# A change to a kernel

A Trainium2 kernel in raw Bass. Each change is traced through the code before it is run; then its result is given, and at the end why.

## The inputs

From the reference program:

~~~python
kernel_name = 'mk_gnn_preln_d2_gnn_r32_e39a25'
~~~

The reference program's inputs, by name, type and shape:

~~~text
x: float32 [3125, 128]
src: int32 [103125]
dst: int32 [103125]
edge_attr_64: float32 [103125, 64]
L0_gnn_W1: float32 [128, 256]
L0_gnn_a_src1: float32 [256]
L0_gnn_a_dst1: float32 [256]
L0_gnn_b1: float32 [256]
L0_gnn_W2: float32 [256, 128]
L0_gnn_a_src2: float32 [128]
L0_gnn_a_dst2: float32 [128]
L0_gnn_b2: float32 [128]
L1_gnn_W: float32 [128, 128]
L1_gnn_att_src: float32 [128]
L1_gnn_att_dst: float32 [128]
L1_gnn_bias: float32 [128]
L1_gnn_We: float32 [64, 128]
L1_gnn_be: float32 [128]
~~~

## The kernel

This version passes the check below. Parts that the changes do not touch are left out, as marked.

~~~python
from collections import namedtuple
from contextlib import ExitStack
import concourse.bass as bass
from concourse import mybir
def gat_stack_kernel(nc, x, edges, apart, W1, a_src1, a_dst1, b1, W2, a_src2, a_dst2, b2,
                     W3, a_src3, a_dst3, b3, out):
    fp32, bf16 = mybir.dt.float32, mybir.dt.bfloat16
    i32, u8, fp8 = mybir.dt.int32, mybir.dt.uint8, mybir.dt.float8e3
    ALU, ACT, AX = mybir.AluOpType, mybir.ActivationFunctionType, mybir.AxisListType
    MAX_OVER_PARTITIONS = bass.bass_isa.ReduceOp.max
    N, D = x.shape
    E = edges.shape[0]
# ... lines 13 to 15 left out
    T = N // P
# ... lines 17 to 30 left out
    NC = T // CT
    CD = CT * P
    CW = CD // WQ
    RING = 8
# ... lines 35 to 43 left out
    LARGEST = 3.4028234663852886e38
# ... lines 45 to 60 left out
    with ctx:
# ... lines 62 to 72 left out
        scratch = sb("scratch", [128, SCRATCH])
# ... lines 74 to 133 left out
        r_src = [sb(f"r_src{i}", [P, T]) for i in range(2)]
# ... lines 135 to 143 left out
        ga = [gathered[:, :, :].rearrange("p g e -> p (g e)").bitcast(fp32)[:, i * CD:(i + 1) * CD] for i in range(2)]
# ... lines 145 to 169 left out
        slot = [ring[s % RING if s < T - 1 else RING] for s in range(T)]
# ... lines 171 to 292 left out
        prod_done = sem("prod_done")
        over_done = sem("over_done")
        rowmax_ok = sem("rowmax_ok")
        first_max = sem("first_max")
# ... lines 297 to 307 left out
        careful_extg = sem("careful_extg")
        careful_scal = sem("careful_scal")
        kappa_one = sem("kappa_one")
        arrived = sem("arrived")
        x_again = sem("x_again")
        y_ready = sem("y_ready")
        careful_y = sem("careful_y")
        out_done = sem("out_done")
        rest_in = sem("rest_in")
        rest_e = sem("rest_e")
        rest_mx = sem("rest_mx")
        rest_p = sem("rest_p")
        rest_pe = sem("rest_pe")
        Steps = namedtuple("Steps", "top_done top_T top_max m_lin rows_ready pe_done raw_ready raw_used z_lin rz_ready "
                                    "x_ready ln_lin ln_stats ln_pool ln_ready g_ready feat_T feat_sb h1_ps h1_half "
                                    "h1_rest h1_sb new_ps new_sb res_lin")
        F = Steps(*(sem(name) for name in Steps._fields))
        K = Steps(*(sem("careful_" + name) for name in Steps._fields))
        N_WEIGHTS, N_CONSTS, KEY_STEPS = 15, 8, 9
        LAYERS = 3
        Q = LAYERS * NC
        AHEAD = 2
        PASS_AHEAD = 6
        EARLY_TILES = 15
        LATE = 20
        FEATS = tuple((t, min(t + 4, T)) for t in range(0, T, 4))
        OWN = ((), (15, 18, 20, 22), (1, 4, 7, 10, 13, 15, 18, 20, 22), (1, 5, 9, 13, 16, 19, 22), (0, 2, 4, 7, 10, 12, 14, 16, 18, 20, 22))
        KEYS_TILE = 4
        FEAT_AT = tuple(KEYS_TILE + 2 + r for r in range(len(FEATS)))
        EXT_AT = FEAT_AT[-1] + 3
        OVER_AT = EXT_AT + 2
        EXPS_AT = OVER_AT + 1
        SECOND = 0
        EARLY_AT, EARLY_TO = EXPS_AT + 4, NT - 4
        EARLY = {t: [] for t in range(NT)}
        for n_ in range(T + SECOND):
            EARLY[EARLY_AT + n_ * (EARLY_TO - EARLY_AT) // (T + SECOND)].append((n_ // T, n_ % T))
        MOVE_AT = max(t for t in range(NT) if any(q == 0 for q, s in EARLY[t])) + 1
        def slot_left(p):
            last = T + p - RING - (1 if p < RING else 0)
            return 1 + max(t for t in EARLY if divmod(last, T) in EARLY[t])
        AHEAD_OF_LAYERS = {t: [p for p in range(SECOND, SECOND + PASS_AHEAD) if p not in OWN[1] and t == slot_left(p)]
                           for t in range(NT + 1)}
        B2_AT = (4, 8, 10, 14, 16)
        ODD = tuple(range(3, T, 2))
        MORE = (0, 6, 12, 18, 22)
        TURN_MORE = (20, 22)
        At = namedtuple("At", "tops chain kappa z stats pool pe act rest_pe rest_act")
        CAREFUL = (At(1, (3, 4, 5, 6), 6, (8, 9, 10), None, (14,), (12, 15, 21), (14, 17, 23), 18, 20),
                   At(1, (3, 4, 5, 6), 6, (8, 9, 10), (13, 14), (14, 19), (18, None, 21), (16, 20, 23), None, None),
                   At(1, (3, 4, 5, 6), 6, (8, 9, 10), None, (14, 17, 20), (None,) * 3, (None,) * 3, None, None))
        FIRST_LAYER = (None,
                       At(14, (15, 15, 16, 16), 16, (17, 17, 18), None, (23,), (21, 23, 27), (23, 25, 29), 25, 27),
                       At(10, (11, 11, 12, 12), 12, (13, 13, 14), None, (20,), (17, 20, 25), (19, 22, 27), 22, 24),
                       At(4, (5, 5, 6, 6), 6, (7, 7, 8), None, (16,), (13, 16, 22), (15, 18, 24), 19, 21))
        USUAL = (At(1, (3, 4, 5, 6), 6, (8, 9, 10), None, (14,), (12, 15, 21), (14, 17, 23), 18, 20),
                 At(1, (2, 2, 3, 3), 4, (4, 4, 4), (9, 9), (11, 15), (15, None, 17), (14, 16, 19), None, None),
                 At(1, (3, 4, 5, 6), 6, (8, 9, 10), None, (14, 17, 20), (None,) * 3, (None,) * 3, None, None))
        BEFORE_LAST = (At(1, (3, 4, 5, 6), 6, (8, 9, 10), None, (14,), (12, 14, 19), (13, 16, 21), 17, 18),
                       At(1, (2, 2, 3, 3), 4, (4, 4, 4), (9, 9), (11, 15), (15, None, 17), (14, 16, 19), None, None))
        TURN = (At(None, (1, 1, 2, 2), 3, (3, 3, 3), None, (11,), (7, 9, 13), (9, 12, 15), 11, 13),
                At(None, (1, 1, 2, 2), 3, (3, 3, 3), (8, 8), (11, 15), (13, None, 15), (13, 14, 16), None, None))
        EXPS = {(0, 0): 1, (1, 0): 2, (1, EARLY_TILES): 3, (1, LATE): 4, (2, 0): 5, (2, EARLY_TILES): 6, (2, LATE): 7}
        EXT_NO = (1, 2, 4)
        LINES = {(0, 0): 1, (1, 0): 2, (1, EARLY_TILES): 3, (2, 0): 4, (2, EARLY_TILES): 5}
        HALVES = ((0, 3), (3, CT))
        def turn(q):
            return q and q % NC == 0
        def spread_tops(q, k0, k1, s0, s1):
            return tuple((s0 + (k - k0) * (s1 - s0) // (k1 - k0), q, k) for k in range(k0, k1))
        AFTER = T
        FIRST_TOPS = (None,
                      spread_tops(0, AHEAD, T, 0, 13) + spread_tops(1, 0, 10, 14, 25) + spread_tops(1, 10, 14, AFTER, AFTER),
                      spread_tops(1, 14, T, 0, 10) + spread_tops(2, 0, 17, 10, 25) + spread_tops(2, 17, 21, AFTER, AFTER),
                      spread_tops(2, 21, T, 0, 4) + spread_tops(3, 0, T, 4, 24) + spread_tops(4, 0, AHEAD, AFTER, AFTER))
        def pool_tiles(q):
            if q < len(OWN):
                return tuple(s for s in range(T) if s not in OWN[q])
            if q < NC:
                return ODD
# ... lines 388 to 394 stand in the diff
            L = (q - 1) // NC
            if q < len(FIRST_LAYER):
                return FIRST_LAYER[q]
            return TURN[L] if turn(q) else BEFORE_LAST[L] if q % NC == NC - 1 and L < 2 else USUAL[L]
        def in_odd(k, q=None):
            if q in (1, 2):
                return k % 2 == 1 and not any(at_ == AFTER and (c, k) == (q, k_) for at_, c, k_ in FIRST_TOPS[q])
            return k >= AHEAD and k % 2 == 1
        LAST_ODD = max(k for k in range(T) if in_odd(k))
        def tops_before_rows(q):
            if q in (2, 3):
                c, k = min((c, k) for at_, c, k in FIRST_TOPS[q - 1] if at_ == AFTER)
                return c * (T + 1) + k
            return q * (T + 1) if q > 1 else 0
        def top_at(q, k):
            if turn(q) and k >= LATE:
                return (21, 21, 22, 22, 23)[k - LATE]
            return (k - AHEAD) * (T - 4) // (T - 1 - AHEAD)
        def join_at(q):
            return top_at(q, T - 1) if turn(q) else top_at(q, T - 1) + 1
        def rows_at(q):
            return 23 if turn(q) else 22
# ... lines 417 to 423 stand in the diff
            return pool_no(q, s) - act_no(q, s)
        def prod_no(q, s):
            return q * T + s - pool_no(q, s)
        def pass_at(q, s):
            if turn(q) and s >= LATE:
                return q * T + 20 + (s - LATE) // 2
            if q and turn(q - 1) and s < PASS_AHEAD:
                return q * T + max(s - PASS_AHEAD, LATE + 2 - T)
            return q * T + s - PASS_AHEAD
        def slot_free(n):
            s = n % T
            return n - RING if s < RING else n - (RING - 1) if s < T - 1 else n - (T - 1)
        block = ctx.enter_context(nc.Block())
        @block.sync
        def _(sp):
            sp.dma_start(sample_i[:, :], apart[0, :, :]).then_inc(edges_in, 16)
            sp.dma_start(w1[:, :], W1).then_inc(weights_in, 16)
            sp.dma_start(w2[:, :, 0:D], W2.rearrange("(k p) f -> p k f", p=128)).then_inc(weights_in, 16)
            sp.dma_start(w3[:, 0:D], W3).then_inc(weights_in, 16)
            for k in range(KH):
                sp.dma_start(b1c[:, k:k + 1], b1[128 * k:128 * (k + 1)].unsqueeze(1)).then_inc(weights_in, 16)
            for i, a in enumerate((a_src1, a_dst1)):
                for k in range(KH):
                    sp.dma_start(av1[:, k, i:i + 1], a[128 * k:128 * (k + 1)].unsqueeze(1)).then_inc(weights_in, 16)
            for v, pair in ((av2, (a_src2, a_dst2)), (av3, (a_src3, a_dst3))):
                for i, a in enumerate(pair):
                    sp.dma_start(v[:, i:i + 1], a.unsqueeze(1)).then_inc(weights_in, 16)
            sp.dma_start(b2r[:, :], b2.unsqueeze(0).broadcast_to([P, D])).then_inc(weights_in, 16)
            sp.dma_start(b3r[:, :], b3.unsqueeze(0).broadcast_to([P, D])).then_inc(weights_in, 16)
            sp.wait_ge(first_in, 16)
            sp.dma_start(xr[:, :, :], x_v).then_inc(x_in, 16)
            sp.wait_ge(gather_in, 16 * (WG - 1))
            sp.wait_ge(x_in, 16)
            sp.dma_start(edge_sb[:, :, :], edges.rearrange("(p k) c -> p k c", p=P)).then_inc(edges_in, 16)
            sp.wait_ge(edges_in, 32)
            def store(c):
                sp.wait_ge(y_ready, c + 1)
                sp.dma_start(out_v[:, c * CT:(c + 1) * CT, :], xr[:, c * CT:(c + 1) * CT, :]).then_inc(out_done, 16)
            def write_lines(L, t0, t1):
                sp.wait_ge(g_done, LINES[L, t0])
                sp.dma_start(g_d[L, t0 * P:t1 * P].rearrange("(t p) -> p t", p=P), g_row[L % 2][:, t0:t1],
                             allow_slow_non_contiguous=True).then_inc(lines_stored, 16)
            def ga_load(q):
                L, c = q // NC, q % NC
                sp.wait_ge(lines_stored, 16 * LINES[L, 0 if L == 0 or c < EARLY_TILES // CT else EARLY_TILES])
                if q > 1:
                    sp.wait_ge(over_done, act_no(q - 1, 0))
                    sp.wait_ge(first_max, max_no(q - 1, 0))
                if q:
                    sp.wait_ge(ga_loaded, 16 * q)
                sp.dma_start(ga[q % 2], g_d[L, c * CD:(c + 1) * CD].unsqueeze(0).broadcast_to([P, CD])
                             ).then_inc(ga_loaded, 16)
            def write_extremes(e):
                sp.wait_ge(ext_ready, e + 1)
                sp.dma_start(ext_d[e, :].rearrange("(p i) -> p i", i=2), ext[:, :]).then_inc(ext_out, 16)
            def spread_extremes(e):
                sp.wait_ge(ext_out, 16 * (e + 1))
                sp.dma_start(ext_rows, ext_d[e, :].unsqueeze(0).broadcast_to([P, 2 * P])).then_inc(ext_in, 16)
            def chunk(q):
                L, c = q // NC, q % NC
                for s in range(T):
                    if s == 0 and q and q < Q - 1 and c < NC - 1:
                        ga_load(q + 1)
                    if c == NC - 1 and L < LAYERS - 1:
                        if s == 1:
                            write_extremes(2 * L + 1)
                        if s == 3:
                            spread_extremes(2 * L + 1)
                        if s == 9:
                            write_lines(L + 1, 0, EARLY_TILES)
                        if s == 16:
                            ga_load(q + 1)
                    if turn(q):
                        if s == LATE:
                            write_extremes(2 * L)
                        if s == T - 1:
                            spread_extremes(2 * L)
                    if L and c == 1 and s == 1:
                        write_lines(L, EARLY_TILES, T)
                    if L == LAYERS - 1 and c and s == 22:
# ... lines 504 to 509 left out
            for q in range(Q):
# ... lines 511 to 544 left out
        def _(pool):
# ... lines 546 to 571 left out
                g.tensor_scalar(r, var, EPS, None, ALU.add).then_inc(S.ln_pool, 1)
                pool.wait_ge(S.ln_pool, n + 1)
                g.tensor_tensor(r, r, half, ALU.pow).then_inc(S.ln_pool, 1)
                g.tensor_scalar(nb, mean, -1.0, None, ALU.mult).then_inc(S.ln_pool, 1)
                pool.wait_ge(S.ln_pool, n + 3)
                g.tensor_tensor(nb, nb, r, ALU.mult).then_inc(S.ln_ready, 1)
            def late_keys():
                hi, lo, dl, ok, tmp, src, dst = (plane[:, 1:WG, :] for plane in (k_hi, k_lo, k_dl, k_ok, k_tmp, src_i, dst_i))
                pool.wait_ge(gather_in, 16 * (WG - 1))
                g.tensor_copy(dl, dst).then_inc(key_lin, 1)
                g.tensor_copy(lo, src).then_inc(key_lin, 1)
                pool.wait_ge(key_lin, 1)
                g.tensor_tensor(dl, dl, win_base[:, 1:WG].unsqueeze(2).broadcast_to([P, WG - 1, SLOTS]),
                                ALU.subtract).then_inc(key_lin, 1)
                pool.wait_ge(key_lin, 2)
                g.tensor_scalar(hi, lo, 1.0 / P, -0.5 + 0.5 / P, ALU.mult, ALU.add).then_inc(key_lin, 1)
                pool.wait_ge(key_lin, 3)
                g.tensor_scalar(ok, dl, float(WQ - 1), 0.0, ALU.min, ALU.max).then_inc(clamp_ok, 1)
                pool.wait_ge(key_lin, 4)
                g.tensor_scalar(hi, hi, MAGIC, 1.0, ALU.add, ALU.mult).then_inc(key_lin, 1)
                pool.wait_ge(key_lin, 5)
                g.tensor_scalar(hi, hi, -MAGIC, 1.0, ALU.add, ALU.mult).then_inc(key_lin, 1)
                pool.wait_ge(key_lin, 6)
                g.tensor_scalar(tmp, hi, -float(P), 0.0, ALU.mult, ALU.add).then_inc(key_lin, 1)
                g.tensor_scalar(hi, hi, float(WQ), 1.0, ALU.mult, ALU.add).then_inc(key_lin, 1)
                pool.wait_ge(key_lin, 7)
                g.tensor_tensor(lo, lo, tmp, ALU.add).then_inc(late_ok, 1)
                pool.wait_ge(key_lin, 8)
                g.tensor_tensor(hi, hi, dl, ALU.add).then_inc(key_lin, 1)
                pool.wait_ge(key_lin, 9)
                pool.wait_ge(inside_ok, 1)
                g.tensor_tensor(hi, hi, ok, ALU.mult).then_inc(late_ok, 1)
            late_keys()
            pool.wait_ge(F.ln_stats, 1)
            norm_scalars(F, mv[:, :, 1], mv[:, :, 0], rstd[:, :], nbias[:, :], neghalf[:, :], 0)
            def normalise_first(r):
                t0, t1 = FEATS[r]
                h, by = hA[:, t0:t1, 0:D], [P, t1 - t0, D]
                g.tensor_tensor(h, xr[:, t0:t1, :], rstd[:, t0:t1].unsqueeze(2).broadcast_to(by), ALU.mult).then_inc(key_lin, 1)
                pool.wait_ge(key_lin, KEY_STEPS + 2 * r + 1)
                g.tensor_tensor(h, h, nbias[:, t0:t1].unsqueeze(2).broadcast_to(by), ALU.add).then_inc(key_lin, 1)
                pool.wait_ge(key_lin, KEY_STEPS + 2 * r + 2)
                g.tensor_scalar(h, h, LARGEST, 0.0, ALU.min, ALU.max).then_inc(g0_ready, 1)
            pool.wait_ge(before_sum, 1)
            pool.wait_ge(F.ln_ready, 1)
            for r in range(len(FEATS)):
                normalise_first(r)
            def scalars(L):
                most, least = extg[L % 2][:, 0:1], extg[L % 2][:, 1:2]
                high, low = wide_ext[L % 2][:, 0:1], wide_ext[L % 2][:, 1:2]
                width, margin = spread[L % 2][:, 0:1], spread[L % 2][:, 1:2]
                n = 5 * L
                pool.wait_ge(extg_ready, L + 1)
                g.tensor_tensor(width, most, least, ALU.add).then_inc(scal_lin, 1)
                g.tensor_scalar(sigma[L % 2][:, :], most, least, (1.0 - SLOPE) / 2, ALU.subtract,
                                ALU.mult).then_inc(scal_lin, 1)
                pool.wait_ge(scal_lin, n + 1)
                g.tensor_scalar(margin, width, 0.5 if L else 0.0, None, ALU.mult).then_inc(scal_lin, 1)
                pool.wait_ge(scal_lin, n + 3)
                g.tensor_scalar(wide_ext[L % 2][:, :], extg[L % 2][:, :], margin, None, ALU.add).then_inc(scal_lin, 1)
                pool.wait_ge(scal_lin, n + 4)
                g.tensor_scalar(tau_a[:, :], low, 0.3, None, ALU.mult).then_inc(scal_lin, 1)
                pool.wait_ge(scal_lin, n + 5)
                g.tensor_scalar(tau[L % 2][:, :], high, -0.7, tau_a[:, :], ALU.mult, ALU.add).then_inc(sig_ready, 1)
            def units(L, t0, t1):
                g.tensor_scalar(a_unit[L % 2][:, t0:t1], ab[L][:, t0:t1, 0], wide_ext[L % 2][:, 1:2], 1.0 / UNIT,
                                ALU.add, ALU.mult).then_inc(unit_ready, 1)
            def cuts(L, t0, t1):
                g.tensor_scalar(b_cut[L % 2][:, t0:t1], ab[L][:, t0:t1, 1], wide_ext[L % 2][:, 1:2], 1.0 - SLOPE,
                                ALU.min, ALU.mult).then_inc(cut_ready, 1)
            def backs(L, t0, t1, n):
                if t0 == 0:
                    pool.wait_ge(sig_ready, L + 1)
                    g.tensor_tensor(shift[L % 2][:, :], sigma[L % 2][:, :], tau[L % 2][:, :], ALU.add).then_inc(back_lin, 1)
                g.tensor_scalar(b_low[L % 2][:, t0:t1], ab[L][:, t0:t1, 1], wide_ext[L % 2][:, 1:2], None, ALU.subtract)
                pool.wait_ge(cut_ready, n + 1)
                g.tensor_tensor(b_rest[:, t0:t1], ab[L][:, t0:t1, 1], b_cut[L % 2][:, t0:t1],
                                ALU.subtract).then_inc(back_lin, 1)
                pool.wait_ge(back_lin, n + 1 + (L + 1))
                g.tensor_scalar(back_of[L % 2][:, t0:t1], b_rest[:, t0:t1], shift[L % 2][:, :], None,
# ... lines 652 to 662 stand in the diff
                    pool.wait_ge(first_max, max_no(q, s) + 1)
                else:
                    pool.wait_ge(rowmax_ok, act_no(q, s) + 1)
                g.tensor_tensor(slot[s], slot[s], C5[:, q % NC, s, :], ALU.mult).then_inc(pool_done, 1)
            def scaled(S, q):
                pool.wait_ge(S.rz_ready, q + 1)
                pool.wait_ge(S.feat_T, min(q, NC))
                g.tensor_tensor(agg, raw[:, :, 0:D], rz[:, :].unsqueeze(2).broadcast_to([P, CT, D]),
                                ALU.mult).then_inc(S.raw_used, 1)
            def post(S, q, part, done):
                L, c = q // NC, q % NC
                xc = xr[:, c * CT:(c + 1) * CT, :]
                if L == 1 and part == 0:
                    scaled(S, q)
                    if S is F:
                        pool.wait_ge(b2_added, (c + 1) * CT)
                    pool.wait_ge(S.raw_used, q + 1)
                    g.tensor_tensor(xc, xc, agg, ALU.add).then_inc(S.x_ready, 1)
                elif L == 1:
                    pool.wait_ge(S.ln_stats, c + 2)
                    pool.wait_ge(S.g_ready, c)
                    norm_scalars(S, mvc[:, :, 1], mvc[:, :, 0], rstd[:, 0:CT], nbias[:, 0:CT], neghalf[:, 0:CT], c * 3 + 3)
                elif part == 0:
                    scaled(S, q)
                elif part == 1:
                    pool.wait_ge(S.raw_used, q + 1)
                    g.tensor_tensor(xc, xc, agg, ALU.add).then_inc(S.res_lin, 1)
                else:
                    pool.wait_ge(S.res_lin, c + 1)
                    g.tensor_tensor(xc, xc, b3r[:, :].unsqueeze(1).broadcast_to([P, CT, D]),
                                    ALU.add).then_inc(done, 1)
            def scale_tiles(L, t0):
                t1 = t0 + CT
                pool.wait_ge(exps_ready, EXPS[L, 0 if L == 0 or t0 < EARLY_TILES else t0])
                if L:
                    pool.wait_ge(F.pe_done, (L * NC - 1) * T + t1)
                else:
                    pool.wait_ge(keys_sb, 2 * WG)
                    pool.wait_ge(h_ones, 1)
                g.tensor_tensor(hB3[:, t0:t1, :], hA[:, t0:t1, :],
                                e_src[L % 2][:, t0:t1].unsqueeze(2).broadcast_to([P, CT, HW]),
                                ALU.mult).then_inc(y_scaled, 1)
            def last_bias():
                xc = xr[:, (NC - 1) * CT:T, :]
                pool.wait_ge(F.g_ready, NC)
                g.tensor_tensor(xc, xc, b3r[:, :].unsqueeze(1).broadcast_to([P, CT, D]), ALU.add).then_inc(b3_added, 1)
            pool.wait_ge(weights_in, 16 * N_WEIGHTS)
            backs(0, 0, T, 0)
            pool.wait_ge(g0_ready, len(FEATS))
            def second_bias(t):
                g.tensor_tensor(xr[:, t, :], xr[:, t, :], b2r[:, :], ALU.add).then_inc(b2_added, 1)
            def chunk(q):
                L, c = q // NC, q % NC
                for s in range(T):
                    if q and s in post_at(q).pool:
                        post(F, q - 1, post_at(q).pool.index(s), y_ready)
                    if c == NC - 1 and L < LAYERS - 1:
                        if s == 11:
                            scalars(L + 1)
                            pool.wait_ge(scal_lin, 5 * (L + 2))
                            cuts(L + 1, 0, EARLY_TILES)
                            units(L + 1, 0, EARLY_TILES)
                            backs(L + 1, 0, EARLY_TILES, 2 * L + 1)
                        if s in (17, 21, 23):
                            scale_tiles(L + 1, (17, 21, 23).index(s) * CT)
                    if turn(q):
                        if s == 3:
                            pool.wait_ge(F.new_sb, q - 1)
                            units(L, EARLY_TILES, LATE)
                        if s == 5:
                            scale_tiles(L, EARLY_TILES)
                        if s == LATE:
                            pool.wait_ge(F.new_sb, q)
                            cuts(L, EARLY_TILES, T)
                            units(L, LATE, T)
                            backs(L, EARLY_TILES, T, 2 * L)
                            scale_tiles(L, LATE)
                    if q == 0 and s % CT == 0:
                        scale_tiles(0, s)
                    if 0 < q < NC and s in B2_AT:
                        second_bias(q * CT + B2_AT.index(s))
                    if q == Q - 1 and s == 22:
                        last_bias()
                    if s in POOL_OF[q]:
# ... lines 747 to 750 left out
            for q in range(Q):
# ... lines 752 to 771 left out
        def _(dve):
# ... lines 773 to 925 left out
            def negative_r(L, t0, t1):
                dve.wait_ge(exps_ready, EXPS[L, t0])
                v.tensor_scalar(r_neg[L % 2][:, t0:t1], r_src[L % 2][:, t0:t1], -1.0, None, ALU.mult).then_inc(rneg_ready, 1)
# ... lines 929 to 1017 left out
            def product(q, s):
# ... lines 1019 to 1021 left out
                if turn(q) and s in FIRST_OWN[q]:
                    dve.wait_ge(exps_ready, EXPS[L, FIRST_OWN[q][s]])
                dve.wait_ge(F.rows_ready, q)
                v.scalar_tensor_tensor(slot[s].rearrange("p (t n) -> p t n", n=P), tiles(ROWU), r_src[L % 2][:, s:s + 1],
                                       C5[:, c, s, :].rearrange("p (t n) -> p t n", n=P),
                                       ALU.max, ALU.mult).then_inc(prod_done, 1)
            def next_top(q, k):
                L = q // NC
                if turn(q) and k in (0, EARLY_TILES, LATE):
# ... lines 1031 to 1038 left out
            def chunk(q):
                L, c = q // NC, q % NC
                for s in range(T):
                    if s not in POOL_OF[q]:
# ... lines 1043 to 1074 left out
                    if turn(q):
# ... lines 1076 to 1086 left out
                elif q < Q - 1:
                    for k in range(AHEAD):
                        next_top(q + 1, k)
            def last_result():
                q = Q - 1
                for part in range(4):
                    fast_maxima(q, part)
                dve.wait_ge(kappa_ready, Q)
                dve.wait_ge(b3_added, 1)
                dve.wait_ge(y_ready, NC - 1)
                for h, (t0, t1) in enumerate(HALVES):
                    z0, z, r, n = zk[:, 0, t0:t1], zk[:, 1, t0:t1], zk[:, 2, t0:t1], 3 * (q + h)
                    scale = kappa[:, (NC - 1) * CT + t0:(NC - 1) * CT + t1]
                    if h == 0:
                        dve.wait_ge(raw_half, Q)
                    else:
                        dve.wait_ge(F.raw_ready, Q)
# ... lines 1104 to 1112 left out
                    dve.wait_ge(F.rz_ready, Q + h)
# ... lines 1114 to 1124 left out
            for q in range(1, Q):
# ... lines 1126 to 1189 left out
            def rest_steps(q):
                with dve.If(dve.value_load(general[0:1, 0:1], min_val=0, max_val=1)):
                    with dve.Fori(0, T) as s:
                        dve.wait_ge(rest_e, q * T + s + 1)
                        v.tensor_tensor(side_c, slot[LEAD - 1], side_c, ALU.max).then_inc(rest_mx, 1)
                        dve.wait_ge(rest_mx, q * T + s + 1)
                        dve.wait_ge(rest_in, 16 * (q * T + s + 1))
                        v.scalar_tensor_tensor(slot[LEAD - 1], side_c, 2.0, rest_sb, ALU.min,
# ... lines 1198 to 1227 left out
            def careful_chunk(q):
# ... lines 1229 to 1240 left out
                for s in range(T):
                    A, B, n = slot[s], side, q * T + s
# ... lines 1243 to 1274 left out
        def _(act):
# ... lines 1276 to 1316 left out
            def exps_src(L, t0, t1):
                a = ab[L][:, t0:t1, 0]
                a_.activation(r_src[L % 2][:, t0:t1], a, ACT.Exp, bias=sigma[L % 2][:, :], scale=-(1.0 - SLOPE))
# ... lines 1320 to 1324 left out
            def first_negative_r():
                act.wait_ge(exps_ready, 1)
                a_.activation(r_neg[0][:, :], r_src[0][:, :], ACT.Copy, scale=-1.0).then_inc(rneg_ready, 1)
# ... lines 1328 to 1374 left out
                if q:
                    act.wait_ge(F.raw_used, q)
                if halves:
                    act.wait_ge(acc_half, q + 1)
                else:
                    act.wait_ge(F.pe_done, (q + 1) * T)
                a_.activation(raw[:, 0:3, :], acc3[0], ACT.Copy).then_inc(raw_half, 1)
                if halves:
                    act.wait_ge(F.pe_done, (q + 1) * T)
                a_.activation(raw[:, 3:CT, :], acc3[1], ACT.Copy).then_inc(F.raw_ready, 1)
            def factors(q):
                c = q % NC
                act.wait_ge(back_ready, q + 1)
                a_.activation(kappa[:, c * CT:(c + 1) * CT], back[:, :], ACT.Exp).then_inc(kappa_ready, 1)
            def row_maximum(q, s):
                L, c, n, A = q // NC, q % NC, q * T + s, slot[s]
                k = act_no(q, s)
                if s == min(p for p in POOL_OF[q] if not by_pool(q, p)):
                    act.wait_ge(ga_loaded, 16 * (q + 1))
                    if q == 0:
                        act.wait_ge(rneg_ready, 1)
                    if turn(q):
                        act.wait_ge(rneg_ready, 3 * L - 1)
                if turn(q) and s - 2 < EARLY_TILES <= s:
                    act.wait_ge(rneg_ready, 3 * L)
                if turn(q) and s - 2 < LATE <= s:
                    act.wait_ge(rneg_ready, 3 * L + 1)
                if n >= RING:
                    act.wait_ge(F.pe_done, slot_free(n))
                a_.activation(A, ga[q % 2], ACT.Relu, bias=r_neg[L % 2][:, s:s + 1]).then_inc(over_done, 1)
                act.wait_ge(over_done, k + 1)
                a_.activation(A, A, ACT.Identity, bias=r_src[L % 2][:, s:s + 1]).then_inc(rowmax_ok, 1)
            def count_stage():
                ahead = [p for p in POOL_OF[0] if not by_pool(0, p)]
                for t in range(NT):
                    if 0 < t - KEYS_TILE < WG:
                        copy_keys(t - KEYS_TILE)
                    if t == EXPS_AT:
                        act.wait_ge(sig_ready, 1)
                        exps_dst(0, 0, T)
                        exps_src(0, 0, T)
                        first_negative_r()
                    if t == MOVE_AT:
                        move_sums(0, True)
                    counts_out(t, 0)
                    if t - 1 in FEAT_AT:
                        attention_out(FEAT_AT.index(t - 1))
                    if t in FEAT_AT:
                        features_out(FEAT_AT.index(t))
                    counts_out(t, 1)
                    while ahead and (0, ahead[0]) in EARLY.get(t + 2, ()):
                        row_maximum(0, ahead.pop(0))
                    for p in AHEAD_OF_LAYERS[t]:
                        row_maximum(1, p)
                for p in AHEAD_OF_LAYERS[NT]:
                    row_maximum(1, p)
            def chunk(q):
                L, c = q // NC, q % NC
                for s in range(SECOND if q == 1 else 0, T):
                    if q:
                        if s == 0 and q > 1:
                            move_sums(q - 1, True)
                        if s == post_at(q).kappa:
                            factors(q - 1)
                        after_sums(F, q - 1, post_at(q), s)
                    if 1 < q <= len(FIRST_LAYER):
                        after_sums(F, q - 2, post_at(q - 1), s + T)
                    if c == NC - 1 and L < LAYERS - 1:
                        if s == 10:
                            act.wait_ge(sig_ready, L + 2)
                            exps_dst(L + 1, 0, EARLY_TILES)
                            exps_src(L + 1, 0, EARLY_TILES)
                        if s == T - 1:
                            act.wait_ge(F.new_sb, q)
                            exps_src(L + 1, EARLY_TILES, LATE)
                    if turn(q):
                        if s == post_at(q).act[2]:
                            act.wait_ge(F.new_sb, q)
                            exps_src(L, LATE, T)
                        if s == 22:
# ... lines 1455 to 1461 stand in the diff
            act.wait_ge(half_out[1], NT + 1)
            for q in range(1, Q):
                chunk(q)
            factors(Q - 1)
            move_sums(Q - 1, True)
            def exps(A, B, a, al, out_sem):
                a_.activation(A.rearrange("p (t n) -> p t n", n=P), tiles(ROWU), ACT.Exp, bias=a)
                a_.activation(B.rearrange("p (t n) -> p t n", n=P), tiles(ROWV), ACT.Exp,
                              bias=al).then_inc(out_sem, 1)
            def rest_steps(q):
                with act.If(act.value_load(general[0:1, 0:1], min_val=0, max_val=1)):
                    act.wait_ge(K.pe_done, q * T + LEAD)
                    with act.Fori(0, T) as s:
                        act.wait_ge(rest_pe, q * T + s + 1)
                        one = bass.ds(s, 1)
                        exps(slot[LEAD - 1], side_c, ab[q // NC][:, one, 0], a_leak[:, one], rest_e)
            def careful_sums(q):
                act.wait_ge(K.pe_done, (q + 1) * T)
                if q:
                    act.wait_ge(K.raw_used, q)
                a_.activation(raw[:, 0:3, :], acc3[0], ACT.Copy)
                a_.activation(raw[:, 3:CT, :], acc3[1], ACT.Copy).then_inc(K.raw_ready, 1)
            def careful_chunk(q):
                L, c = q // NC, q % NC
                act.wait_ge(K.rows_ready, q + 1)
                for s in range(T):
                    n = q * T + s
                    if n >= LEAD:
                        act.wait_ge(K.pe_done, n - (LEAD - 1))
                    if n:
                        act.wait_ge(p_ready, n)
                    exps(slot[s], side, ab[L][:, s, 0:1], a_leak[:, s:s + 1], e_ready)
                    if c:
                        if s == 3:
                            careful_sums(q - 1)
                        after_sums(K, q - 1, CAREFUL[L], s)
                    if s == LEAD - 1:
                        rest_steps(q)
            def careful():
                act.drain().then_inc(arrived, 1)
                act.wait_ge(arrived, 5)
                act.wait_ge(K.ln_ready, 1)
                for t in range(T):
                    last = a_.activation(hA[:, t, 0:D], xr[:, t, :], ACT.Relu, bias=nbias[:, t:t + 1],
                                         scale=rstd[:, t:t + 1])
                last.then_inc(careful_g0, 1)
                act.wait_ge(careful_g0, 1)
                act.wait_ge(h_ones, 1)
                for L in range(LAYERS):
                    if L:
                        act.wait_ge(K.new_sb, L * NC)
                        act.wait_ge(K.pe_done, L * NC * T)
                    a_.activation(hB3[:, :, :], hA[:, :, :], ACT.Copy).then_inc(h_copied, 1)
                    for c in range(NC):
                        careful_chunk(L * NC + c)
                    careful_sums(L * NC + NC - 1)
                    for s in range(T):
                        after_sums(K, L * NC + NC - 1, CAREFUL[L], s)
            act.wait_ge(mode_ready, 1)
            with act.If(act.value_load(slow[0:1, 0:1], min_val=0, max_val=1)):
                careful()
        @block.tensor
        def _(pe):
            mm, tr = nc.tensor.matmul, nc.tensor.transpose
            pe.wait_ge(start_lin, 1)
            pe.wait_ge(consts, N_CONSTS)
            mm(ps[0:P, DIF:DIF + NS], step_up, sampled[:, :], start=True, stop=True).then_inc(steps_ps, 1)
            pe.wait_ge(before_ok, 1)
            pe.wait_ge(steps_sb, 1)
            for g in range(WG):
                last = mm(ps[0:P, CNT + 32 * g:CNT + 32 * g + NS + 1], after_first[:, P * g:P * (g + 1)], steps,
                          start=True, stop=True)
            last.then_inc(before_sum, 1)
            for i, key in enumerate((k_lo, k_hi)):
                pe.wait_ge(keys_ok, i + 1)
                for k in range(KC):
                    n = KEYS0[i] + 128 * k
                    last = tr(ps[0:128, n:n + P], key[:, 0, 128 * k:128 * (k + 1)], ident[0:P, 0:P])
                last.then_inc(keys_T, 1)
            pe.wait_ge(weights_in, 16 * N_WEIGHTS)
# ... lines 1542 to 1629 left out
            def last_products(q):
                for t0, t1 in ((0, 3), (3, CT)):
                    for s in (T - 2, T - 1):
                        for t in range(t0, t1):
                            last = mm(ps[0:P, acc_at(t):acc_at(t) + HW], slot[s][:, P * t:P * (t + 1)],
# ... lines 1635 to 1689 left out
            def first_block(q, s):
# ... lines 1691 to 1693 left out
                if s < T - 2:
                    products(slot[s], hB3[:, s, :], F.pe_done, s == 0, False, q if s == 0 else 0)
# ... lines 1696 to 1711 left out
            def chunk(q):
                L, c = q // NC, q % NC
                for s in range(SECOND if q == 1 else 0, T):
                    if s in POOL_OF[q]:
# ... lines 1716 to 1720 left out
                    if s < T - 2:
                        products(slot[s], hB3[:, s, :], F.pe_done, s == 0, False, q if s == 0 else 0)
                    elif s == T - 1:
                        if q == Q - 1:
# ... lines 1725 to 1734 left out
                    if s == rows_at(q) and q < Q - 1:
# ... lines 1736 to 1743 left out
            for q in range(1, Q):
# ... lines 1745 to 1774 left out
            def rest_steps(q):
                with pe.If(pe.value_load(general[0:1, 0:1], min_val=0, max_val=1)):
                    with pe.Fori(0, T) as s:
                        pe.wait_ge(rest_p, q * T + s + 1)
                        products(slot[LEAD - 1], hB3[:, bass.ds(s, 1), :].rearrange("p o f -> p (o f)"),
                                 rest_pe, False, False)
            def careful_chunk(q):
# ... lines 1782 to 1794 left out
                for s in range(T):
                    pe.wait_ge(p_ready, q * T + s + 1)
                    products(slot[s], hB3[:, s, :], K.pe_done, False, s == T - 1)
# ... lines 1798 to 1838 left out
~~~

## The check

Each version is built for the chip and then run in the instruction-level simulator with its race detector on. The run must end, and the outputs must be finite and agree with the reference within bounds. A version can fail by a data race, a semaphore race, a deadlock, NaN or inf, wrong values, a read of memory that it has not written, or a refusal by the build. The simulator fills memory that was never written with NaN and refuses most reads of bytes that still belong to an earlier tile.

## Change 1, to the kernel above

~~~diff
--- before.py
+++ after.py
@@ -388,7 +388,10 @@
             if turn(q):
                 return tuple(sorted(ODD + TURN_MORE))
             return tuple(sorted(ODD + MORE[(1 if q < 2 * NC else 0):]))
-        POOL_OF = tuple(pool_tiles(q) for q in range(Q))
+        ALONE = ((7, 18), (4, 20), (4, 20))
+        def alone(q):
+            return ALONE[q // NC] if q > 1 and not turn(q) else ()
+        POOL_OF = tuple(tuple(sorted(pool_tiles(q) + alone(q))) for q in range(Q))
         FIRST_OWN = {q: {min(s for s in range(t, T) if s not in POOL_OF[q]): t for t in (0, EARLY_TILES, LATE)}
                      for q in range(NC, Q, NC)}
         def post_at(q):
@@ -417,7 +420,7 @@
         def pool_no(q, s):
             return sum(len(POOL_OF[i]) for i in range(q)) + sum(1 for i in POOL_OF[q] if i < s)
         def by_pool(q, s):
-            return q == 0 and not (s % 4 == 3 and s < 16) or q == 1 and s < SECOND
+            return q == 0 and not (s % 4 == 3 and s < 16) or q == 1 and s < SECOND or s in alone(q)
         def act_no(q, s):
             return sum(1 for i in range(q + 1) for k in POOL_OF[i] if (i, k) < (q, s) and not by_pool(i, k))
         def max_no(q, s):
@@ -652,11 +655,11 @@
                                 ALU.subtract).then_inc(back_low, 1)
             def first_maximum(q, s):
                 n = q * T + s
-                if s == 0:
+                if s == min(p for p in POOL_OF[q] if by_pool(q, p)):
                     pool.wait_ge(ga_loaded, 16 * (q + 1))
                 if n >= RING and n != T - 1:
                     pool.wait_ge(F.pe_done, slot_free(n))
-                g.tensor_scalar(slot[s], ga[q], LARGEST, r_src[0][:, s:s + 1], ALU.min, ALU.max).then_inc(first_max, 1)
+                g.tensor_scalar(slot[s], ga[q % 2], LARGEST, r_src[q // NC % 2][:, s:s + 1], ALU.min, ALU.max).then_inc(first_max, 1)
             def block_product(q, s):
                 if by_pool(q, s):
                     first_maximum(q, s)
@@ -1455,7 +1458,7 @@
                             exps_dst(L, EARLY_TILES, T)
                     for i in (q, q + 1):
                         for p in POOL_OF[i] if i < Q else ():
-                            if pass_at(i, p) == q * T + s:
+                            if pass_at(i, p) == q * T + s and not by_pool(i, p):
                                 row_maximum(i, p)
             count_stage()
             act.wait_ge(half_out[0], NT + 1)
~~~

### Trace

1. The hunks, in order.
   - Hunk 1 adds `ALONE` and `alone(q)`, and builds `POOL_OF[q]` as `sorted(pool_tiles(q) + alone(q))`. It touches every count derived from `POOL_OF`.
   - Hunk 2 extends `by_pool` with `s in alone(q)`. It touches `act_no` and `max_no`.
   - Hunk 3 makes `first_maximum` wait on `ga_loaded` at the chunk's first by-pool tile, and reads `ga[q % 2]` and `r_src[q // NC % 2]`. It writes `slot[s]` and increments `first_max`.
   - Hunk 4 stops ACT from issuing `row_maximum` for by-pool tiles.

2. Constants. `turn(q) and k >= LATE` indexes five values by `k - LATE` with LATE = 20, so T = 25. `HALVES` and the second `B2_AT` loop give CT = 5, hence NC = 5 and Q = 15. `alone` is empty for q = 0, 1, 5, 10. It is (7, 18) for q = 2, 3, 4 and (4, 20) for q = 6..9 and 11..14.

3. Hunk 3's operands. `tensor_scalar` on Pool reads SBUF `ga` and a [P, 1] `r_src` column and writes an SBUF ring slot. The old form had the same shape with other indices, and no PSUM is involved, so the operands are legal. In q = 2 it reads `ga[0]` and `r_src[0]`. `r_src[0]` is written by `exps_src(0, 0, T)`, and Pool waited on `exps_ready` in `scale_tiles(0, ...)` during q = 0, before this point. For q = 2 the minimum by-pool tile is 7, so `ga_loaded >= 48` stands before the first read.

4. Is the slot free when Pool writes it in q = 2? For s = 7, n = 57 and `slot_free` gives 49. The last user of ring[7] is tile 23 of q = 1, index 48, which count 49 covers. For s = 18, n = 68 gives 61. The last user of ring[2] is s = 10, index 60, which 61 covers. Both writes follow PE's reads.

5. Can `ga` be overwritten while Pool reads it? `ga_load(4)` refills `ga[0]`. It waits `over_done >= act_no(3, 0)` and `first_max >= max_no(3, 0)`. `max_no(3, 0)` counts 21 by-pool tiles of q = 0 (25 less 3, 7, 11, 15), none of q = 1, and two of q = 2: 23. Pool's increments reach 23 once (2, 18) is done. The reload is therefore behind both readers.

6. ACT's side. `row_maximum` takes its first-tile waits at the minimum tile not by pool. With hunk 4 ACT skips 7 and 18, and `act_no` excludes them too, so `over_done >= k + 1` matches ACT's own increments.

7. Are the added tiles really new to `POOL_OF`? `pool_tiles(q)` for q < 5 returns every s that is not in `OWN[q]`.
   - q = 2: `OWN[2]` = (1, 4, 7, 10, 13, 15, 18, 20, 22) holds 7 and 18, so both move from DVE to Pool once.
   - q = 4: `OWN[4]` = (0, 2, 4, 7, 10, 12, 14, 16, 18, 20, 22) holds both.
   - q = 3: `OWN[3]` = (1, 5, 9, 13, 16, 19, 22) holds neither 7 nor 18. `pool_tiles(3)` already contains both, and concatenation adds them again.
   - q = 6..9: ODD with 6, 12, 18, 22 lacks 4 and 20. q = 11..14 adds 0 and still lacks them.
   
   So `POOL_OF[3]` is (0, 2, 3, 4, 6, 7, 7, 8, 10, 11, 12, 14, 15, 17, 18, 18, 20, 21, 23, 24), 20 entries for 18 distinct tiles. `sorted` does not remove duplicates.

8. How often is each duplicate executed? Pool's chunk loop tests `if s in POOL_OF[q]` once per s, so tile 7 is handled once. `block_product` calls `first_maximum` once, giving one `first_max` increment. The counts differ: `pool_no(3, s)` sums one per entry, so for s above 7 it is one too many, and from q = 4 on it is two too many through `len(POOL_OF[3])`.

9. Does the over-count reach a printed wait? `max_no(q, s)` is `pool_no(q, s) - act_no(q, s)`. `act_no` iterates the same tuple but drops by-pool entries, and both 7s are by-pool, so the extra entry stays in the difference.
   - (3, 7): `max_no` = 21 + 0 + 2 = 23, wait for 24. Increments after its own maximum: 24. Pool proceeds.
   - (3, 18): entries 7, 7 precede it, so `max_no` = 23 + 2 = 25 and the wait is `first_max >= 26`. Increments: 24, plus this tile's own one, 25.
   
   `pool.wait_ge(first_max, max_no(q, s) + 1)` needs 26. The only printed increment of `first_max` is in `first_maximum`, on Pool's own queue. The next call, (4, 7), lies behind this wait. Pool stands there for ever.

10. Could the rest end without Pool? PE needs the product of (3, 18), whose `pool_done` follows the stalled wait. With PE stopped, ring slots are not released, so ACT stops at `F.pe_done` and no output store can come. The run cannot end.

11. Other effects of the duplicate. `prod_no(3, s)` is `q * T + s - pool_no`, so it is one too small for s = 9, 13, 16. If PE's wait uses it, PE could read slot[9] before DVE's product is complete. Conversely a `pool_done` wait built on `pool_no` would ask for one product more than needed. PE's waits in lines 1716 to 1720 are left out, so neither can be settled. DVE's product may also be finished by then. Such a race is possible, not shown.

12. Layers 1 and 2. At q = 6 Pool's tile 4 reads `r_src[1]` column 4 and `ga[0]`, with `ga_loaded` awaited at the minimum by-pool tile 4. Tile 20 reads a column from `exps_src(L, LATE, T)`. Pool's `scale_tiles(L, LATE)` in the turn chunk waits `exps_ready` first. These places are sound, but the program never gets to them.

13. Weighing. Chunk 2 is consistent. In chunk 3 the duplicated 7 makes Pool wait for `first_max` 26 where at most 25 exists, on every schedule and by printed lines. The shortened `prod_no` could bring an earlier data race on slot[9], but that depends on unseen waits. The forecast is a deadlock, Pool stuck at q = 3, s = 18, with a reported race as the second possibility.

Verdict before the run: it deadlocks (chance of passing: 2 in 100).

### Result

The version failed with a data race.

~~~text
RaceCondition: Single-core race (core 0)
WRITE(scratch) without proper synchronization with prior op READ(scratch) which is PE instruction #1839, but this WRITE is only synchronized with PE instructions through #1818.
Prior Instruction I-13410 :  PE Matmult wait:S[prod_done]>=13 out=[dt.float32@ps_set:[[4096, 125], [1, 129]]] in=[dt.float32@hB_set+1161:[[3225, 125], [1, 129]], dt.float32@scratch_set+8817:[[13960, 125], [1, 125]]] start_tensor_calc=False stop_tensor_calc=False tile_size=(128, 128) tile_position=(0, 0) 
Current Instruction I-1989 : DVE TensorScalarPtr wait:S[rows_ready]>=3 out=[dt.float32@scratch_set+8817:[[13960, 125], [1, 625]]] in=[dt.float32@ps_set+1024:[[4096, 125], [128, 5], [1, 125]], dt.float32@r_src0_set+9:[[25, 125], [1, 1]], dt.float8e3@C_set+52500:[[78125, 125], [1, 625]]] op0=AluOpType.max reverse0=False op1=AluOpType.mult reverse1=False apply_transpose=False is_tensor_scalar_addr=False is_scalar_tensor_tensor=True is_tensor_tensor_scan=False negate_second_output=False  update:S[prod_done]++1
~~~

## Trying a fix

Step 11 found it, with step 7's duplicates. C offset 52500 is 84 * 625, hence q = 3, s = 9. Its matmul waits `prod_done` >= 13, but DVE's product there is the fourteenth. `POOL_OF[3]` must name tiles 7 and 18 once, which restores all its counts.

~~~diff
--- before.py
+++ after.py
@@ -392,5 +392,5 @@
         def alone(q):
             return ALONE[q // NC] if q > 1 and not turn(q) else ()
-        POOL_OF = tuple(tuple(sorted(pool_tiles(q) + alone(q))) for q in range(Q))
+        POOL_OF = tuple(tuple(sorted(set(pool_tiles(q) + alone(q)))) for q in range(Q))
         FIRST_OWN = {q: {min(s for s in range(t, T) if s not in POOL_OF[q]): t for t in (0, EARLY_TILES, LATE)}
                      for q in range(NC, Q, NC)}
~~~

With distinct entries, `prod_no(3, 9)` becomes 13, so a wait for one more is 14 and covers DVE's product. `max_no(3, 18)` becomes 24, so Pool waits for 25, which exists, and step 9's deadlock goes too. Tiles 7 and 18 of q = 3 stay by Pool, as the change wants. The remaining risk is a left-out wait that relied on ACT's maxima or DVE's former tiles; the printed slot, `ga` and `r_src` waits cover the new accesses. Chance of passing: 87 in 100.

The patched version passed the check.

The run confirms that distinct entries end the reported race, and the stall of step 9 did not occur; the patched version was not run on a chip. The patch cures the fault and adds no wait. In q = 3 the patched version differs from the first kernel only in that the maxima of tiles 7 and 18 move from ACT to Pool; DVE keeps all its products there. The forecast's "a wait for one more" rests on a left-out PE line, but the message prints the value of that wait: 13, which is the short `prod_no(3, 9)` of 12 plus one.

## Why change 1 failed

The deciding rule is that a wait must count the consumer's own producer. It comes from the code and the message: `prod_no` is the complement of a count of entries, while the DVE chunk loop issues one product for each s that is not in `POOL_OF[q]`. The two agree only if the tuple has no repeats. Before the change it had none: the comprehension over `range(T)` gives each s once, and `ODD` shares no tile with `MORE` or `TURN_MORE`.

A second fault has the same root. Pool's own wait must count increments that can come, and at (3, 18) it asked for 26 where 25 was the most. With distinct entries `max_no(3, 18)` is 21 + 2 + 1 = 24, and the wait is for 25.

The Trainium skill's architecture overview calls unsynchronised access to the same memory a real hazard, so a chip could multiply stale data (not run).

The trace in hindsight. Step 13 went wrong in ranking. Step 11 had found that `prod_no(3, s)` is one short at tile 9 and named slot[9], yet the stall at (3, 18) was put first. The product of tile 9 stands before that of tile 18 in the chunk loops, so the race could be met before the stall. PE's wait is in left-out lines, which made the doubt about its form fair; the message settled it. That DVE may have finished by then is timing, not ordering, so it did not make the race doubtful.

Step 11 also stopped at 9, 13 and 16: for tiles 19 and 22 of q = 3, and for everything from q = 4, `prod_no` is two short. Step 8 has the same slip: `pool_no(3, s)` is one too many only for s from 8 to 18, and two too many above 18.

The stall arithmetic of step 9 recounts correctly. It is a second fault, which the failing run did not reach. The patched version lacks it, since the same edit corrects `max_no`.

To carry over. When a change merges tile lists from which semaphore counts are derived, check each chunk's list for duplicates and recount every count built on it, the other engine's complement included. Then rank the faults by the first tile where a wait falls short of its own producer or asks for more than can come.
